# A change to a kernel

A Trainium2 kernel in raw Bass. Each change is traced through the code before it is run; then its result is given, and at the end why.

## The inputs

The reference program's inputs, by name, type and shape:

~~~text
L0_attn_x: float32 [8, 256, 256]
L0_attn_Wq: float32 [256, 2048]
L0_attn_bq: float32 [2048]
L0_attn_Wk: float32 [256, 512]
L0_attn_bk: float32 [512]
L0_attn_Wv: float32 [256, 512]
L0_attn_bv: float32 [512]
L0_attn_Wo: float32 [2048, 256]
L0_attn_bo: float32 [256]
L0_ffn_router_w: float32 [64, 256]
L0_ffn_w1: float32 [64, 96, 256]
L0_ffn_v1: float32 [64, 96, 256]
L0_ffn_w2: float32 [64, 96, 256]
~~~

## The kernel

This version passes the check below. Parts that the changes do not touch are left out, as marked.

~~~python
import concourse.bass as bass
from concourse import mybir
from contextlib import ExitStack, contextmanager
import numpy as np
B, S, D = 8, 256, 256
P = 128
T = B * S
TILES = T // P
KD = D // P
H, DH, KV = 16, 128, 4
G = H // KV
E, F, C = 64, 96, 32
EG = 4
GROUPS = E // EG
ROW = D + E
BLOCKS = 4
BT = T // BLOCKS
EPS = 1e-5
SCALE = 1.0 / float(np.sqrt(DH))
LOWEST = -3.0e38
ROOT_BITS = float(0x5f3759df)
STEPS = 16
WORK_PER_BLOCK = KV * (G + 1) + KD + STEPS + 4 + 2
CHUNK = 256
CHUNKS = T // CHUNK
PARTS = 4
PG = GROUPS // PARTS
SPLITS = KD + 2 + 2
class Tally:
    def __init__(self, sem):
        self.sem, self.fixed, self.turn = sem, 0, None
    def add(self, n=1):
        self.fixed += n
        return self.now()
    def now(self, back=0):
        value = self.fixed - back
        return value if self.turn is None else self.turn + value
@contextmanager
def turns(engine, count, rates):
    with engine.Fori(0, count) as i:
        before = [t.fixed for t, _ in rates]
        for t, per in rates:
            t.turn = i * per
        yield i
        for (t, per), was in zip(rates, before):
            assert t.fixed - was == per, (t.fixed - was, per)
    for t, per in rates:
        t.fixed += per * (count - 1)
        t.turn = None
def macaron_kernel(nc, x_in, wq_in, bq_in, wk_in, bk_in, wv_in, bv_in, wo_in, bo_in, router_in, up_in, down_in, out):
    f32, f32r, i32, u32 = mybir.dt.float32, mybir.dt.float32r, mybir.dt.int32, mybir.dt.uint32
    ALU, ACT, AX = mybir.AluOpType, mybir.ActivationFunctionType, mybir.AxisListType
    ds = bass.ds
    table = nc.dram_tensor("token_table", (T + 1, ROW), f32).ap()
    ctx = ExitStack()
    with ctx:
        def sem(name):
            return ctx.enter_context(nc.semaphore(name))
        def sb(stack, name, shape, dt=f32):
            return stack.enter_context(nc.sbuf_tensor(name, shape, dt))
        x = sb(ctx, "x", [P, TILES, D])
        ident = sb(ctx, "ident", [P, P])
        token_of_column = sb(ctx, "token_of_column", [P, CHUNK])
        token_i32 = sb(ctx, "token_i32", [P, CHUNK], i32)
        quadrant = sb(ctx, "quadrant", [P, EG])
        router_w = sb(ctx, "router_w", [P, KD, E])
        bq = sb(ctx, "bq", [P, H])
        bk = sb(ctx, "bk", [P, KV])
        bv = sb(ctx, "bv", [P, KV])
        bo = sb(ctx, "bo", [P, KD])
        warmed = sb(ctx, "warmed", [P, 1])
        stats = sb(ctx, "stats", [P, TILES, 6])
        ln = sb(ctx, "ln", [P, 6, TILES])
        mean, rstd = ln[:, 0, :], ln[:, 1, :]
        slot_token = sb(ctx, "slot_token", [P, GROUPS])
        slot_index = sb(ctx, "slot_index", [P, GROUPS], u32)
        slot_weight = sb(ctx, "slot_weight", [P, GROUPS])
        held_token = sb(ctx, "held_token", [P, GROUPS])
        last_token = sb(ctx, "last_token", [P, 2])
        limit = sb(ctx, "limit", [1, 1], i32)
        zero_row = sb(ctx, "zero_row", [1, ROW])
        UP, DOWN = EG * KD * 2 * F, EG * D
        def homes(stack, name, count):
            ups, downs = sb(stack, f"up_{name}", [P, count, UP]), sb(stack, f"down_{name}", [F, count, DOWN])
            return [(ups[:, n, :].rearrange("p (j k f) -> p j k f", j=EG, k=KD), downs[:, n, :].rearrange("f (j d) -> f j d", j=EG),
                     sem(f"loaded_{name}{n}")) for n in range(count)]
        with ExitStack() as lent:
            homes_q = homes(lent, "q", 4)
        wq = [sb(ctx, f"wq_{n}", [P, KD, H * DH], f32r) for n in ("hi", "lo")]
        wk = [sb(ctx, f"wk_{n}", [P, KD, KV * DH], f32r) for n in ("hi", "lo")]
        wv = [sb(ctx, f"wv_{n}", [P, KD, KV * DH], f32r) for n in ("hi", "lo")]
        with ExitStack() as lent:
            homes_o = homes(lent, "o", 3)
        wo = [sb(ctx, f"wo_{n}", [P, H, D], f32r) for n in ("hi", "lo")]
        moe = ExitStack()
        with moe:
            with ExitStack() as ring:
                homes_r = homes(ring, "r", 3)
            with ExitStack() as ring:
                onehot = sb(ring, "onehot", [P, PARTS, PG, CHUNK], f32r)
                sb(ring, "rest_of_homes", [P, 3 * (UP + DOWN) - GROUPS * CHUNK])
                router = ExitStack()
                with router:
                    xn = sb(router, "xn", [P, TILES, D])
                    xnT = sb(router, "xnT", [P, 2, 2, KD, P])
# ... lines 106 to 108 left out
                    struck = sb(router, "struck", [P, TILES, E])
                    chosen = sb(router, "chosen", [P, TILES // 2, 2, E])
                    expw = sb(router, "expw", [P, TILES, E])
                    wsum = sb(router, "wsum", [P, 2, TILES])
                    exp8 = sb(router, "exp8", [P, TILES, 8])
                    key_i32 = sb(router, "key_i32", [P, T // 2], i32)
                    key_of_column = sb(router, "key_of_column", [P, T // 2])
                    keys = sb(router, "keys", [P, T // 2])
                    best = sb(router, "best", [P, C])
                    merged = sb(router, "merged", [E, 2 * C])
                    slot_keys = sb(router, "slot_keys", [E, C])
                    pieces = [sb(router, f"piece{n}", [P, 2048]) for n in range(3)]
                experts = ExitStack()
                with experts:
                    slots = sb(experts, "slots", [P, 4, ROW])
                    slotsT = sb(experts, "slotsT", [P, 2, KD, P])
                    gate = sb(experts, "gate", [P, 2, F])
                    hidden = sb(experts, "hidden", [P, 2, F])
                    hiddenT = sb(experts, "hiddenT", [F, 2, P])
                    weight4 = sb(experts, "weight4", [P, 2, EG])
                    y_parts = sb(experts, "y_parts", [P, GROUPS, 2, D], f32r)
                    with ExitStack() as ring:
                        homes_e = homes(ring, "e", 3)
                    sumT = sb(experts, "sumT", [P, KD, T])
                    wo_piece = sb(experts, "wo_piece", [P, 2048])
                    sb(experts, "rest_of_homes_e", [P, 3 * (UP + DOWN) - KD * T - 2048])
        with ExitStack() as attention:
            xn4 = sb(attention, "xn4", [P, 4, D])
            xT = [sb(attention, f"xT_{n}", [P, KD, BT], f32r) for n in ("hi", "lo")]
            q = [sb(attention, f"q_{n}", [P, 2, G, BT], f32r) for n in ("hi", "lo")]
            k = [sb(attention, f"k_{n}", [P, 2, BT], f32r) for n in ("hi", "lo")]
            v = [sb(attention, f"v_{n}", [P, 4, KV * DH], f32r) for n in ("hi", "lo")]
            probs = sb(attention, "probs", [P, 2, 4, S])
            probsT = [sb(attention, f"probsT_{n}", [P, 2, 2, S], f32r) for n in ("hi", "lo")]
            o = [sb(attention, f"o_{n}", [P, 2, 2, S], f32r) for n in ("hi", "lo")]
            yT = sb(attention, "yT", [P, KD, BT])
            negmax = sb(attention, "negmax", [P, 2, 4])
            rowsum = sb(attention, "rowsum", [P, 2, 4])
            rowinv = sb(attention, "rowinv", [P, 2, 4])
        bank = [ctx.enter_context(nc.psum_tensor(f"bank{n}", [P, 512], f32)) for n in range(8)]
        sums_ps = [[bank[4], bank[6], bank[7], bank[3]], [bank[0], bank[1], bank[2], bank[5]]]
        scores_ps, probsT_ps, work_ps, out_ps = bank[0:2], bank[2:4], bank[4:6], bank[6:8]
        x_loaded = [sem(f"x_loaded{n}") for n in range(4)]
        small_loaded = sem("small_loaded")
        piece_loaded = [sem(f"piece_loaded{n}") for n in range(5)]
        weights_high = sem("weights_high")
        weights_split = sem("weights_split")
        bq_scaled = sem("bq_scaled")
        constants = sem("constants")
        key_raw = sem("key_raw")
        key_ready = sem("key_ready")
        setup_link = sem("setup_link")
        link = sem("dve_link")
        zero_stored = sem("zero_stored")
        xn_ready = sem("xn_ready")
# ... lines 164 to 170 left out
        shifted = sem("shifted")
        exps = sem("exps")
        chosen_ready = sem("chosen_ready")
        scaled_ready = sem("scaled_ready")
        shifted8 = sem("shifted8")
        winv_ready = sem("winv_ready")
        weights_ready = sem("weights_ready")
        chosenT_raw = sem("chosenT_raw")
        first_ready = sem("first_ready")
        slot_raw = sem("slot_raw")
        slot_ready = sem("slot_ready")
        table_written = sem("table_written")
        gathered = [sem(f"gathered{n}") for n in range(4)]
        slotsT_raw = sem("slotsT_raw")
        slotsT_ready = sem("slotsT_ready")
        up_done = sem("up_done")
        gate_ready = sem("gate_ready")
        hidden_ready = sem("hidden_ready")
        hiddenT_raw = sem("hiddenT_raw")
        hiddenT_ready = sem("hiddenT_ready")
        down_done = sem("down_done")
        weight_ready = sem("weight_ready")
        y_high = sem("y_high")
        down_free = sem("down_free")
        onehot_free = [sem(f"onehot_free{n}") for n in range(2)]
# ... lines 196 to 225 left out
        AHEAD = [len(homes_r + homes_o), len(homes_q + homes_r + homes_o)]
        last_of_e = [max(g for g in range(GROUPS) if layer_homes[layer][g] in homes_e) for layer in range(2)]
        def home(layer, g):
            return layer_homes[layer][g]
        def loads_before(layer, g):
            place = home(layer, g)[2]
            return sum(home(l, n)[2] is place for l in range(2) for n in range(GROUPS) if (l, n) <= (layer, g))
        def halves(t, n):
            return [w[:, n * H // 2:(n + 1) * H // 2, :] for w in t]
        splits = [(pieces[kd][:], wq_in[kd * P:kd * P + P, :], [(pieces[kd][:], *[w[:, kd, :] for w in wq])], SCALE) for kd in range(KD)]
        both = pieces[2][:].rearrange("p (w k n) -> p w k n", w=2, k=KD)
        splits.append((None, None, [(both[:, n], *[w[:] for w in t]) for n, t in enumerate((wk, wv))], 1.0))
        wide = wo_piece[:].rearrange("p (h d) -> p h d", d=D)
        for n in range(2):
            splits.append((wide, wo_in[n * T // 2:(n + 1) * T // 2, :].rearrange("(h p) d -> p h d", p=P),
                           [(wide, *halves(wo, n))], 1.0))
        def place(n):
            return n // 4 % KV, n % 4 // 2, n % 2
        first_fills = [("xT", 0, 0), ("xT", 1, 0), ("k", 0, 0), ("q", 0, 0), ("q", 1, 0), ("v", 0, 0),
                       ("v", 1, 0), ("q", 2, 0), ("q", 3, 0)]
        SCORES_AT = 6
        def fills(n, last):
            if last and n >= 12:
                return []
            kv = (n // 4 + 1) % KV
            r = n % 4
            more = [("k", 0, kv), ("q", 0, kv)] if r == 0 else [("q", r, kv)]
            if n == 11 and not last:
                more += [("xT", h, 0) for h in range(KD)]
            tile = {14: 0, 15: 1, 0: 2, 16: 2, 1: 3}.get(n)
            if tile is not None:
                more.append(("v", tile, 0))
            return more
        def each_chunk(engine, most, run):
            def two(pair):
                for n in range(2):
                    c = pair * 2 + n
                    with engine.If(most >= c * CHUNK):
                        run(c, bank[n])
            two(0)
            with engine.If(most >= 2 * CHUNK):
                with engine.Fori(1, CHUNKS // 2) as pair:
                    two(pair)
        block = ctx.enter_context(nc.Block())
        @block.sync
        def _(sp):
            for n in range(4):
                sp.dma_start(x[:, 4 * n:4 * n + 4, :],
                             x_in[512 * n:512 * n + 512, :].rearrange("(a p) d -> p a d", p=P)).then_inc(x_loaded[n], 16)
            for dst, src in ((router_w, router_in), (bq, bq_in), (bk, bk_in), (bv, bv_in), (bo, bo_in)):
                sp.dma_start(dst[:], src).then_inc(small_loaded, 16)
            for n in range(KD):
                sp.dma_start(splits[n][0], splits[n][1]).then_inc(piece_loaded[n], 16)
            for n, src in enumerate((wk_in, wv_in)):
                sp.dma_start(both[:, n], src.rearrange("(k p) n -> p k n", p=P)).then_inc(piece_loaded[2], 16)
            xn_seen, weights_seen, downs_seen = Tally(xn_ready), Tally(weights_ready), Tally(down_done)
            def load(layer, g):
                up_home, down_home, loaded = home(layer, g)
                sp.dma_start(up_home, up_in[g * P:g * P + P, :].rearrange("p (j k f) -> p j k f", j=EG, k=KD)).then_inc(loaded, 16)
                sp.dma_start(down_home, down_in[g * F:g * F + F, :].rearrange("f (j d) -> f j d", j=EG)).then_inc(loaded, 16)
            def expert_layer(layer):
                rows = table[0:T, :].rearrange("(h p b) e -> h p b e", h=2, p=P)
                for n in range(4):
                    sp.wait_ge(xn_ready, xn_seen.add(4))
                    for half in range(2):
                        sp.dma_start(rows[half, :, 2 * n:2 * n + 2, 0:D],
                                     xn[:, 4 * n + half:4 * n + half + 3:2, :]).then_inc(table_written, 16)
                sp.wait_ge(weights_ready, weights_seen.add())
                for half in range(2):
                    sp.dma_start(rows[half, :, :, D:ROW],
                                 expw[:, half:TILES:2, :]).then_inc(table_written, 16)
                sp.wait_ge(slot_ready, 2 * layer + 2)
                if layer == 0:
                    sp.wait_ge(weights_split, 4)
                sp.wait_ge(gathered[3], 16 * (GROUPS // 4 * layer + 1))
                groups, loads = ((5, 4), (2, 1))[layer]
                before = downs_seen.now()
                for g in range(AHEAD[layer], GROUPS):
                    earlier = [n for n in range(g) if home(layer, n) is home(layer, g)]
                    after = max([(g - AHEAD[layer]) * groups // loads] + [n + 1 for n in earlier])
                    if after:
                        sp.wait_ge(down_done, before + after)
                    if layer == 0 and g == GROUPS - 3:
                        assert earlier[-1] >= last_of_e[0]
                        sp.dma_start(splits[3][0], splits[3][1]).then_inc(piece_loaded[3], 16)
                    load(layer, g)
                downs_seen.add(GROUPS)
            for g in range(AHEAD[0]):
                load(0, g)
            expert_layer(0)
            sp.wait_ge(weights_split, 5)
            sp.dma_start(splits[4][0], splits[4][1]).then_inc(piece_loaded[4], 16)
            sp.wait_ge(work_ready, len(first_fills) + len(fills(0, False)) + 1 + (BLOCKS - 1) * (WORK_PER_BLOCK - 2)
                       + sum(len(fills(n, True)) + 1 for n in range(1, 11)) + len(fills(11, True)))
            for g in range(len(homes_q)):
                load(1, g)
            sp.wait_ge(attention_done, 1)
            for g in range(len(homes_q), AHEAD[1]):
                load(1, g)
            expert_layer(1)
            sp.wait_ge(limit_ready, 2)
            most = nc.sync.value_load(limit[0:1, 0:1], min_val=0, max_val=T)
            with nc.sync.If(most >= T // 2):
                sp.wait_ge(late_final[1], B // 2)
            result = out.rearrange("(b h p) d -> h p b d", h=2, p=P)
            sp.dma_start(result[1], x[:, 1:TILES:2, :]).then_inc(out_stored, 16)
            for m in range(B // 2):
                sp.wait_ge(x_final, B // 2 + m + 1)
                sp.dma_start(result[0, :, 2 * m:2 * m + 2, :], x[:, 4 * m:4 * m + 3:2, :]).then_inc(out_stored, 16)
            sp.wait_ge(out_stored, 16 * (1 + B // 2))
        @block.gpsimd
        def _(pool):
            nc.gpsimd.memset(ident[:], 0.0).then_inc(setup_link, 1)
            nc.gpsimd.iota(token_i32[:], pattern=[[1, CHUNK]], base=0, channel_multiplier=0).then_inc(setup_link, 1)
            nc.gpsimd.memset(zero_row[:], 0.0).then_inc(setup_link, 1)
            pool.wait_ge(setup_link, 3)
            nc.gpsimd.affine_select(out=ident[:], in_=ident[:], compare_op=ALU.not_equal, fill=1.0, base=0,
                                    pattern=[[-1, P]], channel_multiplier=1).then_inc(constants, 1)
            nc.gpsimd.tensor_copy(token_of_column[:], token_i32[:]).then_inc(constants, 1)
            pool.wait_ge(constants, 2)
            pool.dma_start(table[T:T + 1, :], zero_row[0:1, :]).then_inc(zero_stored, 16)
            raw, tops, exp_seen = Tally(key_raw), Tally(top8_ready), Tally(exps)
            scales = Tally(scaled_ready)
            masks, inv, slot_seen = Tally(chosen_ready), Tally(winv_ready), Tally(slot_ready)
            written = Tally(table_written)
            moved, weighed = Tally(slotsT_raw), Tally(weight_ready)
            def expert_layer(layer):
                for half in range(2):
                    nc.gpsimd.iota(key_i32[64 * half:64 * half + 64, :], pattern=[[-1, 4], [-1024, 2], [-8, P]],
                                    base=T - 4 * half, channel_multiplier=0).then_inc(key_raw, 1)
                    pool.wait_ge(key_raw, raw.add())
                nc.gpsimd.tensor_copy(key_of_column[:], key_i32[:]).then_inc(key_ready, 1)
                pool.wait_ge(top8_ready, tops.add(4))
                nc.gpsimd.tensor_tensor(expw[:], logits[:], top8[:, :, 0:1].to_broadcast([P, TILES, E]),
                                        ALU.subtract).then_inc(shifted, 1)
                pool.wait_ge(exps, exp_seen.add(2))
                pool.wait_ge(winv_ready, inv.add())
                nc.gpsimd.tensor_tensor(expw[:], expw[:], wsum[:, 1, :].unsqueeze(2).to_broadcast([P, TILES, E]),
                                        ALU.mult).then_inc(scaled_ready, 1)
                pool.wait_ge(chosen_ready, masks.add(4))
                pool.wait_ge(scaled_ready, scales.add())
                nc.gpsimd.tensor_tensor(
                    expw[:].rearrange("p (h i) e -> p h i e", h=2), expw[:].rearrange("p (h i) e -> p h i e", h=2),
                    chosen[:].rearrange("p i h e -> p h i e"), ALU.mult).then_inc(weights_ready, 1)
                pool.wait_ge(slot_ready, slot_seen.add(2))
                pool.wait_ge(table_written, written.add(160))
                pool.wait_ge(zero_stored, 16)
                for g in range(GROUPS):
                    if g >= 4:
                        pool.wait_ge(slotsT_raw, moved.add())
                        pool.wait_ge(weight_ready, weighed.add())
                    nc.gpsimd.indirect_dma_start(
                        out=slots[:, g % 4, :], out_offset=None, in_=table[:, :],
                        in_offset=bass.IndirectOffsetOnAxis(ap=slot_index[:, g:g + 1], axis=0),
                    ).then_inc(gathered[g % 4], 16)
                moved.add(4)
                weighed.add(4)
                pool.wait_ge(down_done, GROUPS * layer + last_of_e[layer] + 1)
                nc.gpsimd.memset(sumT[:], 0.0).then_inc(sumT_zeroed, 1)
            def split_low(n):
                for m, (whole, hi, lo) in enumerate(splits[n][2]):
                    pool.wait_ge(weights_high, sum(len(p[2]) for p in splits[:n]) + m + 1)
                    nc.gpsimd.tensor_tensor(lo, whole, hi.bitcast(f32), ALU.subtract).then_inc(weights_split, 1)
            expert_layer(0)
            for n in range(3, 5):
                split_low(n)
            pool.wait_ge(attention_done, 1)
            expert_layer(1)
        @block.scalar
        def _(act):
            xnT_seen, logits_seen, shift_seen = Tally(xnT_raw), Tally(logits_raw), Tally(shifted)
            logitsT_seen = Tally(logitsT_raw)
            sT_seen, up_seen, hT_seen, down_seen = Tally(slotsT_raw), Tally(up_done), Tally(hiddenT_raw), Tally(down_done)
            weight_seen = Tally(weight_ready)
            def slot_step(s, parity, nxt, cur, prev):
                if prev:
                    act.wait_ge(hiddenT_raw, hT_seen.add())
                    nc.scalar.copy(hiddenT[:, 1 - parity, :], bank[5 - parity][0:F, 0:P]).then_inc(hiddenT_ready, 1)
                if nxt:
                    act.wait_ge(slotsT_raw, sT_seen.add())
                    nc.scalar.copy(slotsT[:, 1 - parity, :, :].rearrange("p k t -> p (k t)"),
                                   bank[1 - parity][:, 0:KD * P]).then_inc(slotsT_ready, 1)
                if cur:
                    act.wait_ge(up_done, up_seen.add())
                    nc.scalar.activation(gate[:, parity, :], bank[2 + parity][:, 0:F], ACT.Silu).then_inc(gate_ready, 1)
                if prev:
                    act.wait_ge(weight_ready, weight_seen.add())
                    act.wait_ge(down_done, down_seen.add())
                    nc.scalar.activation(y_parts[:, ds(s - 1, 1), 0, :].rearrange("p a d -> p (a d)"), bank[7 - parity][:, 0:D],
                                         ACT.Identity, scale=slot_weight[:, ds(s - 1, 1)]).then_inc(y_high, 1)
            def warm(function):
                nc.scalar.activation(warmed[:], bo[:, 0:1], function)
            def expert_layer(layer):
                if layer == 0:
                    warm(ACT.Exp)
                def copies(i, parity, before=True):
                    for pair in range(2):
                        act.wait_ge(xnT_raw, xnT_seen.add())
                        nc.scalar.copy(xnT[:, pair].rearrange("p t k c -> p (t k c)"), bank[pair][:]).then_inc(xnT_ready, 1)
                    if before:
                        copy_logits(i - 1)
                    act.wait_ge(logitsT_raw, logitsT_seen.add())
                    nc.scalar.copy(logitsT[:], bank[3 + parity][0:E, :]).then_inc(logitsT_ready, 1)
                def copy_logits(i):
                    act.wait_ge(logits_raw, logits_seen.add())
                    nc.scalar.copy(logits[:, 4 * i:4 * i + 4, :].rearrange("p t e -> p (t e)"),
                                   bank[2][:, 0:4 * E]).then_inc(logits_ready, 1)
                for i in range(4):
                    copies(i, i % 2, i > 0)
                copy_logits(3)
                if layer == 0:
                    split_high(2)
                act.wait_ge(shifted8, layer + 1)
                nc.scalar.activation(exp8[:], exp8[:], ACT.Exp).then_inc(exps, 1)
                act.wait_ge(shifted, shift_seen.add())
                nc.scalar.activation(expw[:], expw[:], ACT.Exp).then_inc(exps, 1)
                warm(ACT.Silu)
                act.wait_ge(slotsT_raw, sT_seen.add())
                nc.scalar.copy(slotsT[:, 0, :, :].rearrange("p k t -> p (k t)"), bank[0][:, 0:KD * P]).then_inc(slotsT_ready, 1)
                slot_step(0, 0, True, True, False)
                with turns(nc.scalar, 3, [(hT_seen, 4), (sT_seen, 4), (up_seen, 4), (weight_seen, 4), (down_seen, 4)]) as i:
                    for u in range(4):
                        slot_step(i * 4 + 1 + u, (1 + u) % 2, True, True, True)
                for s in range(13, GROUPS + 1):
                    slot_step(s, s % 2, s < GROUPS - 1, s < GROUPS, True)
                if layer == 0:
                    split_high(3)
                act.wait_ge(limit_ready, layer + 1)
                act.wait_ge(sumT_zeroed, layer + 1)
                most = nc.scalar.value_load(limit[0:1, 0:1], min_val=0, max_val=T)
                def keep(c, sums):
                    act.wait_ge(onehot_free[layer], c * PARTS + 2 * PARTS)
                    nc.scalar.copy(sumT[:, :, c * CHUNK:c * CHUNK + CHUNK] if isinstance(c, int) else
                                   sumT[:, :, ds(c * CHUNK, CHUNK)],
                                   sums[:].rearrange("p (k t) -> p k t", k=KD)).then_inc(sum_free[layer], 1)
                each_chunk(nc.scalar, most, keep)
                nc.scalar.drain().then_inc(sumT_ready, 1)
            def split_high(n):
                act.wait_ge(piece_loaded[n], 16 * (2 if splits[n][0] is None else 1))
                for whole, hi, _ in splits[n][2]:
                    nc.scalar.activation(hi, whole, ACT.Copy, scale=splits[n][3]).then_inc(weights_high, 1)
# ... lines 467 to 472 left out
            uses = [0]
            def take_high(dst, bias=None):
                act.wait_ge(work_ready, work_seen.add())
                src = work_ps[uses[0] % 2]
                uses[0] += 1
                src = src[:] if dst.ndim == 2 else src[:].rearrange("p (h s) -> p h s", h=2)
                if bias is None:
                    nc.scalar.copy(dst, src).then_inc(work_high, 1)
                else:
                    nc.scalar.activation(dst, src, ACT.Identity, bias=bias).then_inc(work_high, 1)
            def take_fill(what, n, kv):
                if what == "k":
                    take_high(k[0][:, kv % 2, :], bk[:, kv:kv + 1])
                elif what == "q":
                    take_high(q[0][:, kv % 2, n, :], bq[:, G * kv + n:G * kv + n + 1])
                else:
                    take_high((xT if what == "xT" else v)[0][:, n, :])
            def exps_of(n, head):
                act.wait_ge(scores_ready, scores_seen.add())
                act.wait_ge(negmax_ready, max_seen.add())
                for qt in range(2):
                    t = 2 * head + qt
                    nc.scalar.activation(probs[:, n % 2, t, :], scores_ps[head][:, qt * S:qt * S + S], ACT.Exp,
                                         bias=negmax[:, n % 2, t:t + 1],
                                         accum_out=rowsum[:, n % 2, t:t + 1]).then_inc(exp_ready, 1)
            def output():
                act.wait_ge(y_raw, y_seen.add())
                for d in range(KD):
                    nc.scalar.activation(yT[:, d, :], out_ps[d][:], ACT.Identity, bias=bo[:, d:d + 1]).then_inc(yT_ready, 1)
# ... lines 502 to 538 left out
        def _(dve):
            linked = Tally(link)
            def tie(ins):
                ins.then_inc(link, 1)
                dve.wait_ge(link, linked.add())
            nc.vector.sem_inc(down_free, 2)
            tie(nc.vector.memset(quadrant[:], 0.0))
# ... lines 546 to 556 left out
            def spread(tiles):
                for a in tiles:
                    last = nc.vector.bn_stats(stats[:, a, :], x[:, a, :])
                return last
            def moment_steps(a, b):
                even, odd = stats[:, a:b, 1], stats[:, a:b, 4]
                mean_, rstd_, half_gap, gap2, var = (ln[:, n, a:b] for n in range(5))
                def after_last(op, *args):
                    dve.wait_ge(link, linked.now())
                    op(*args).then_inc(link, 1)
                    linked.add()
# ... lines 568 to 580 left out
            def moments(a, b):
                for step in moment_steps(a, b):
                    step()
                dve.wait_ge(link, linked.now())
            def normalise(a, b):
                for a in range(a, b):
                    nc.vector.tensor_scalar(xn[:, a, :], x[:, a, :], mean[:, a:a + 1], rstd[:, a:a + 1],
                                            ALU.subtract, ALU.mult).then_inc(xn_ready, 1)
            def slot_step(s, parity, u, cur, prev):
                if cur:
                    dve.wait_ge(gathered[u], arrived[u].add(16))
                    tie(nc.vector.tensor_tensor(weight4[:, parity, :], slots[:, u, ds(s + D, EG, step=GROUPS)],
                                                quadrant[:], ALU.mult))
                    nc.vector.tensor_reduce(slot_weight[:, ds(s, 1)], weight4[:, parity, :], AX.X, ALU.add).then_inc(weight_ready, 1)
                    dve.wait_ge(gate_ready, gates_seen.add())
                    nc.vector.tensor_tensor(hidden[:, parity, :], gate[:, parity, :], bank[2 + parity][:, F:2 * F],
                                            ALU.mult).then_inc(hidden_ready, 1)
                if prev:
                    dve.wait_ge(y_high, high_seen.add())
                    nc.vector.scalar_tensor_tensor(
                        y_parts[:, ds(s - 1, 1), 1, :].rearrange("p a d -> p (a d)"), bank[7 - parity][:, 0:D],
                        slot_weight[:, ds(s - 1, 1)],
                        y_parts[:, ds(s - 1, 1), 0, :].rearrange("p a d -> p (a d)").bitcast(f32),
                        ALU.mult, ALU.subtract).then_inc(down_free, 1)
            def expert_layer(layer):
                for n in range(4):
# ... lines 607 to 617 left out
                    nc.vector.tensor_scalar(chosen[:, n % 2 * 4:n % 2 * 4 + 4, n // 2, :], struck[:, 4 * n:4 * n + 4, :],
                                            0.99 * LOWEST, None, ALU.is_lt).then_inc(chosen_ready, 1)
                dve.wait_ge(key_ready, key_seen.add())
                for n in range(2):
# ... lines 622 to 625 left out
                for n in range(C // 8):
# ... lines 627 to 629 left out
                    if n == 0:
                        dve.wait_ge(exps, 2 * layer + 1)
                        tie(nc.vector.tensor_reduce(wsum[:, 0, :], exp8[:], AX.X, ALU.add))
                        tie(nc.vector.reciprocal(wsum[:, 1, :], wsum[:, 0, :]))
                        nc.vector.tensor_scalar(wsum[:, 1, :], wsum[:, 1, :], 0.5, None, ALU.mult).then_inc(winv_ready, 1)
                nc.vector.tensor_copy(merged[:, 0:C], best[0:E, :])
                tie(nc.vector.tensor_copy(merged[:, C:2 * C], best[E:P, :]))
# ... lines 637 to 642 left out
                dve.wait_ge(slot_raw, slot_seen.add())
                for dst in (slot_token, slot_index):
                    nc.vector.tensor_scalar(dst[:], bank[4][:, 0:GROUPS], -1.0, float(T), ALU.mult, ALU.add).then_inc(slot_ready, 1)
                dve.wait_ge(slot_ready, 2 * layer + 2)
                tie(nc.vector.scalar_tensor_tensor(held_token[:], slot_token[:], float(T), slot_token[:], ALU.is_lt, ALU.mult))
                nc.vector.tensor_reduce(last_token[:, 0:1], held_token[:], AX.X, ALU.max).then_inc(last_token_ready, 1)
                if layer == 0:
                    split_low(2)
                slot_step(0, 0, 0, True, False)
                dve.wait_ge(last_token_raw, layer + 1)
                tie(nc.vector.reduce_max(last_token[0:1, 1:2], bank[5][0:1, 0:P], AX.X))
                nc.vector.tensor_copy(limit[:], last_token[0:1, 1:2]).then_inc(limit_ready, 1)
                with turns(nc.vector, 3, [(linked, 4), (gates_seen, 4), (high_seen, 4)] + [(t, 16) for t in arrived]) as i:
                    for u in range(4):
                        slot_step(i * 4 + 1 + u, (1 + u) % 2, (1 + u) % 4, True, True)
                for s in range(13, GROUPS + 1):
                    slot_step(s, s % 2, s % 4, s < GROUPS, True)
                dve.wait_ge(limit_ready, layer + 1)
                most = nc.vector.value_load(limit[0:1, 0:1], min_val=0, max_val=T)
                def mark(c, _):
                    dve.wait_ge(sum_link[layer], c + 1)
                    for part in range(PARTS):
                        dve.wait_ge(onehot_free[layer], c * PARTS + part + 1)
                        nc.vector.tensor_tensor(
                            onehot[:, part, :, :], token_of_column[:].unsqueeze(1).to_broadcast([P, PG, CHUNK]),
                            slot_token[:, PG * part:PG * part + PG].unsqueeze(2).to_broadcast([P, PG, CHUNK]),
                            ALU.is_equal).then_inc(onehot_ready[layer], 1)
                    dve.wait_ge(onehot_ready[layer], c * PARTS + PARTS)
                    nc.vector.tensor_scalar(slot_token[:], slot_token[:], -float(CHUNK), None,
                                            ALU.add).then_inc(sum_link[layer], 1)
                each_chunk(nc.vector, most, mark)
                with nc.vector.If(most >= T // 2):
                    for m in range(B // 2):
                        dve.wait_ge(late_raw[layer], m + 1)
# ... lines 677 to 679 left out
            def add_sums(half, m):
                xa = x[:, 4 * m + half:4 * m + half + 3:2, :]
                return nc.vector.tensor_tensor(xa, xa, sums_ps[half][m][:].rearrange("p (a d) -> p a d", a=2), ALU.add)
            def add_early(m):
                dve.wait_ge(sums_raw, sums_seen.add())
                add_sums(0, m).then_inc(x_final, 1)
            def split_low(n):
                dve.wait_ge(weights_high, sum(len(p[2]) for p in splits[:n + 1]))
                for whole, hi, lo in splits[n][2]:
                    nc.vector.scalar_tensor_tensor(lo, whole, splits[n][3], hi.bitcast(f32), ALU.mult,
                                                   ALU.subtract).then_inc(weights_split, 1)
            def first_keys(n):
                return slot_keys[:, 8 * n:8 * n + 8]
# ... lines 693 to 712 left out
            dve.wait_ge(small_loaded, 80)
            nc.vector.tensor_scalar(bq[:], bq[:], SCALE, None, ALU.mult).then_inc(bq_scaled, 1)
            dve.wait_ge(bq_scaled, 1)
            high_work, pT_high = Tally(work_high), Tally(probsT_high)
            scores_seen, exp_seen, y_seen = Tally(scores_ready), Tally(exp_ready), Tally(y_ready)
            uses, taken = [0], Tally(work_taken)
            def normalise_tokens(i):
                for t in range(4):
                    a = i * 4 + t if isinstance(i, int) else i * 4 + (t + 4)
                    last = nc.vector.tensor_scalar(xn4[:, t, :], x[:, ds(a, 1), :].rearrange("p a d -> p (a d)"),
                                                   mean[:, ds(a, 1)], rstd[:, ds(a, 1)], ALU.subtract, ALU.mult)
                last.then_inc(xn4_ready, 1)
            def take_low(hi, lo, bias=None):
                dve.wait_ge(work_high, high_work.add())
                src = work_ps[uses[0] % 2]
                uses[0] += 1
                src = src[:] if hi.ndim == 2 else src[:].rearrange("p (h s) -> p h s", h=2)
                if bias is None:
                    nc.vector.tensor_tensor(lo, src, hi.bitcast(f32), ALU.subtract).then_inc(work_taken, 1)
                else:
                    nc.vector.scalar_tensor_tensor(lo, src, bias, hi.bitcast(f32), ALU.add, ALU.subtract).then_inc(work_taken, 1)
                taken.add()
            def take_fill(what, n, kv):
                if what == "k":
                    take_low(*[t[:, kv % 2, :] for t in k], bk[:, kv:kv + 1])
                elif what == "q":
                    take_low(*[t[:, kv % 2, n, :] for t in q], bq[:, G * kv + n:G * kv + n + 1])
                else:
                    take_low(*[t[:, n, :] for t in (xT if what == "xT" else v)])
            def maxima(n):
                for head in range(2):
                    dve.wait_ge(scores_ready, scores_seen.add())
                    nc.vector.reduce_max(negmax[:, n % 2, 2 * head:2 * head + 2],
                                         scores_ps[head][:].rearrange("p (t s) -> p t s", t=2), AX.X,
                                         negate=True).then_inc(negmax_ready, 1)
            def normalise_probs(n):
                dve.wait_ge(exp_ready, exp_seen.add(4))
                tie(nc.vector.reciprocal(rowinv[:, n % 2, :], rowsum[:, n % 2, :]))
                for t in range(4):
                    last = nc.vector.tensor_scalar(probs[:, n % 2, t, :], probs[:, n % 2, t, :],
                                                   rowinv[:, n % 2, t:t + 1], None, ALU.mult)
                last.then_inc(probs_ready, 1)
# ... lines 755 to 767 left out
            def chores(count):
                while between and count:
                    between.pop(0)()
                    count -= 1
            def step(n, i=None, last=False):
                kv, bb, hp = place(n)
                if not (last and n == 15):
# ... lines 775 to 807 left out
            while between:
                between.pop(0)()
            with turns(nc.vector, BLOCKS - 1, [(linked, 16), (high_work, WORK_PER_BLOCK - 2), (taken, WORK_PER_BLOCK), (pT_high, 32),
                                               (scores_seen, 32), (exp_seen, 64), (y_seen, 2)]) as i:
                for n in range(1, STEPS + 1):
                    step(n, i)
            for n in range(1, STEPS):
                step(n, last=True)
            moments(0, TILES - 4)
            last = output(BLOCKS - 1)
# ... lines 818 to 826 left out
        def _(pe):
            mm = nc.tensor.matmul
            xn_seen, xnT_seen, logits_taken = Tally(xn_ready), Tally(xnT_ready), Tally(logits_ready)
            chosen_seen, keys_seen = Tally(chosen_ready), Tally(first_ready)
            arrived = [Tally(s) for s in gathered]
            sT_seen, hidden_seen, hT_seen = Tally(slotsT_ready), Tally(hidden_ready), Tally(hiddenT_ready)
            free_seen, logitsT_seen = Tally(down_free), Tally(logitsT_ready)
            def transpose_slots(s, parity, u):
                pe.wait_ge(gathered[u], arrived[u].add(16))
                for kd in range(KD):
                    last = nc.tensor.transpose(bank[parity][:, kd * P:kd * P + P],
                                               slots[:, u, kd * P:kd * P + P], ident[:])
                last.then_inc(slotsT_raw, 1)
            def slot_step(layer, s, parity, nxt, cur, prev):
                if prev:
                    pe.wait_ge(hidden_ready, hidden_seen.add())
                    nc.tensor.transpose(bank[5 - parity][0:F, 0:P], hidden[:, 1 - parity, :], ident[:]).then_inc(hiddenT_raw, 1)
                if nxt:
                    transpose_slots(s + 1, 1 - parity, (s + 1) % 4)
                if cur:
                    pe.wait_ge(slotsT_ready, sT_seen.add())
                    up_home, _, loaded = home(layer, s)
                    pe.wait_ge(loaded, 32 * loads_before(layer, s))
                    for kd in range(KD):
                        for j in range(EG):
                            last = mm(bank[2 + parity][32 * j:32 * j + 32, 0:2 * F], slotsT[:, parity, kd, 32 * j:32 * j + 32],
                                      up_home[:, j, kd, :], start=kd == 0, stop=kd == KD - 1, tile_position=(0, 32 * j))
                    last.then_inc(up_done, 1)
                if prev:
                    pe.wait_ge(hiddenT_ready, hT_seen.add())
                    down_home = home(layer, s - 1)[1]
                    pe.wait_ge(down_free, free_seen.add())
                    for j in range(EG):
                        last = mm(bank[7 - parity][32 * j:32 * j + 32, 0:D], hiddenT[:, 1 - parity, 32 * j:32 * j + 32],
                                  down_home[:, j, :], start=True, stop=True, tile_position=(0, 32 * j))
                    last.then_inc(down_done, 1)
            def expert_layer(layer):
                def logits_of(n):
                    pe.wait_ge(logitsT_ready, logitsT_seen.add())
                    if logits_taken.now() > 0:
                        pe.wait_ge(logits_ready, logits_taken.now())
                    for t in range(4):
                        last = nc.tensor.transpose(bank[2][:, t * E:t * E + E], logitsT[:, t * P:t * P + P], ident[0:E, 0:E])
                    last.then_inc(logits_raw, 1)
                    logits_taken.add()
                def transpose_tokens(u):
                    pe.wait_ge(xn_ready, xn_seen.add(2))
                    for t in range(2):
                        for kd in range(KD):
                            c = (2 * t + kd) * P
                            last = nc.tensor.transpose(bank[u % 2][:, c:c + P], xn[:, 2 * u + t, kd * P:kd * P + P], ident[:])
                    last.then_inc(xnT_raw, 1)
# ... lines 879 to 913 left out
                def sum_chunk(c, sums):
                    pe.wait_ge(sum_free[layer], c + 1)
                    for part in range(PARTS):
                        pe.wait_ge(onehot_ready[layer], c * PARTS + part + 1)
                        for g in range(PG):
                            for low in range(2):
                                for kd in range(KD):
                                    last = mm(sums[:, kd * CHUNK:kd * CHUNK + CHUNK],
                                              y_parts[:, PG * part + g, low, kd * P:kd * P + P], onehot[:, part, g, :],
                                              start=part == g == low == kd == 0,
                                              stop=low == 1 and PG * part + g == GROUPS - 1, skip_group_check=True)
                        last.then_inc(onehot_free[layer], 1)
# ... lines 926 to 928 left out
                def back(half, signal):
                    for m in range(B // 2):
                        for n in range(2):
                            for kd in range(KD):
                                c = n * D + kd * P
                                last = nc.tensor.transpose(sums_ps[half][m][:, c:c + P], columns[:, kd, half, 2 * m + n, :], ident[:])
                        last.then_inc(signal, 1)
                with nc.tensor.If(most >= T // 2):
                    back(1, late_raw[layer])
                back(0, sums_raw)
            pe.wait_ge(constants, 2)
            pe.wait_ge(small_loaded, 80)
            expert_layer(0)
# ... lines 942 to 945 left out
            def work(*needed):
                back = min([1] + [uses[0] - last_use[what] for what in needed])
                if issued.turn is not None or issued.fixed > back:
                    pe.wait_ge(work_taken, issued.now(back=back))
                issued.add()
                uses[0] += 1
                return work_ps[(uses[0] - 1) % 2]
            def three(dst, w, m, start, stop, shared=False):
                mm(dst, w[0], m[0], start=start, stop=False, skip_group_check=shared)
                mm(dst, w[0], m[1], start=False, stop=False, skip_group_check=shared)
                return mm(dst, w[1], m[0], start=False, stop=stop, skip_group_check=shared)
            def on_chip(what):
                pe.wait_ge(work_taken, issued.now(back=uses[0] - last_use[what]))
# ... lines 959 to 985 left out
            def transpose_probs(n):
                pe.wait_ge(probs_ready, probs_seen.add())
                for head in range(2):
                    for qt in range(2):
                        for c in range(2):
                            last = nc.tensor.transpose(probsT_ps[head][:, c * S + qt * P:c * S + qt * P + P],
                                                       probs[:, n % 2, 2 * head + qt, c * P:c * P + P], ident[:])
                    last.then_inc(probsT_raw, 1)
            def output_product(n):
                kv, bb, hp = place(n)
                on_chip("o")
                for d in range(KD):
                    for head in range(2):
                        last = three(out_ps[d][:, bb * S:bb * S + S], [a[:, G * kv + 2 * hp + head, d * P:d * P + P] for a in wo],
                                     [a[:, n % 2, head, :] for a in o], n % STEPS == 0 and head == 0, n % STEPS == STEPS - 1 and head == 1,
                                     shared=True)
                if n % STEPS == STEPS - 1:
                    last.then_inc(y_raw, 1)
            def output():
                pe.wait_ge(yT_ready, yT_seen.add(KD))
                for pair in range(2):
                    ps = work()
                    for t in range(2):
                        for d in range(KD):
                            c = (2 * pair + t) * P
                            last = nc.tensor.transpose(ps[:, t * D + d * P:t * D + d * P + P], yT[:, d, c:c + P], ident[:])
                    last.then_inc(y_ready, 1)
# ... lines 1013 to 1055 left out
def kernel(L0_attn_x, L0_attn_Wq, L0_attn_bq, L0_attn_Wk, L0_attn_bk, L0_attn_Wv, L0_attn_bv, L0_attn_Wo, L0_attn_bo,
# ... lines 1057 to 1059 left out
    def arr(a):
        return np.ascontiguousarray(a)
# ... lines 1062 to 1074 left out
    args = [nc.dram_tensor(n, a.shape, mybir.dt.from_np(a.dtype), kind="ExternalInput").ap() for n, a in arrays.items()]
    result = nc.dram_tensor("out", (T, D), mybir.dt.float32, kind="ExternalOutput").ap()
# ... lines 1077 to 1080 left out
~~~

## The check

Each version is built for the chip and then run in the instruction-level simulator with its race detector on. The run must end, and the outputs must be finite and agree with the reference within bounds. A version can fail by a data race, a semaphore race, a deadlock, NaN or inf, wrong values, a read of memory that it has not written, or a refusal by the build. The simulator fills memory that was never written with NaN and refuses most reads of bytes that still belong to an earlier tile.

## Change 1, to the kernel above

~~~diff
--- before.py
+++ after.py
@@ -22,6 +22,7 @@
 STEPS = 16
 WORK_PER_BLOCK = KV * (G + 1) + KD + STEPS + 4 + 2
 CHUNK = 256
+RING = 8
 CHUNKS = T // CHUNK
 PARTS = 4
 PG = GROUPS // PARTS
@@ -61,7 +62,6 @@
         x = sb(ctx, "x", [P, TILES, D])
         ident = sb(ctx, "ident", [P, P])
         token_of_column = sb(ctx, "token_of_column", [P, CHUNK])
-        token_i32 = sb(ctx, "token_i32", [P, CHUNK], i32)
         quadrant = sb(ctx, "quadrant", [P, EG])
         router_w = sb(ctx, "router_w", [P, KD, E])
         bq = sb(ctx, "bq", [P, H])
@@ -118,9 +118,11 @@
                     merged = sb(router, "merged", [E, 2 * C])
                     slot_keys = sb(router, "slot_keys", [E, C])
                     pieces = [sb(router, f"piece{n}", [P, 2048]) for n in range(3)]
+                with ExitStack() as setup:
+                    token_i32 = sb(setup, "token_i32", [P, CHUNK], i32)
                 experts = ExitStack()
                 with experts:
-                    slots = sb(experts, "slots", [P, 4, ROW])
+                    slots = sb(experts, "slots", [P, RING, ROW])
                     slotsT = sb(experts, "slotsT", [P, 2, KD, P])
                     gate = sb(experts, "gate", [P, 2, F])
                     hidden = sb(experts, "hidden", [P, 2, F])
@@ -180,7 +182,7 @@
         slot_raw = sem("slot_raw")
         slot_ready = sem("slot_ready")
         table_written = sem("table_written")
-        gathered = [sem(f"gathered{n}") for n in range(4)]
+        gathered = [sem(f"gathered{n}") for n in range(RING)]
         slotsT_raw = sem("slotsT_raw")
         slotsT_ready = sem("slotsT_ready")
         up_done = sem("up_done")
@@ -297,7 +299,7 @@
                 sp.wait_ge(slot_ready, 2 * layer + 2)
                 if layer == 0:
                     sp.wait_ge(weights_split, 4)
-                sp.wait_ge(gathered[3], 16 * (GROUPS // 4 * layer + 1))
+                sp.wait_ge(gathered[3], 16 * (GROUPS // RING * layer + 1))
                 groups, loads = ((5, 4), (2, 1))[layer]
                 before = downs_seen.now()
                 for g in range(AHEAD[layer], GROUPS):
@@ -371,15 +373,15 @@
                 pool.wait_ge(table_written, written.add(160))
                 pool.wait_ge(zero_stored, 16)
                 for g in range(GROUPS):
-                    if g >= 4:
+                    if g >= RING:
                         pool.wait_ge(slotsT_raw, moved.add())
                         pool.wait_ge(weight_ready, weighed.add())
                     nc.gpsimd.indirect_dma_start(
-                        out=slots[:, g % 4, :], out_offset=None, in_=table[:, :],
+                        out=slots[:, g % RING, :], out_offset=None, in_=table[:, :],
                         in_offset=bass.IndirectOffsetOnAxis(ap=slot_index[:, g:g + 1], axis=0),
-                    ).then_inc(gathered[g % 4], 16)
-                moved.add(4)
-                weighed.add(4)
+                    ).then_inc(gathered[g % RING], 16)
+                moved.add(RING)
+                weighed.add(RING)
                 pool.wait_ge(down_done, GROUPS * layer + last_of_e[layer] + 1)
                 nc.gpsimd.memset(sumT[:], 0.0).then_inc(sumT_zeroed, 1)
             def split_low(n):
@@ -443,10 +445,7 @@
                 act.wait_ge(slotsT_raw, sT_seen.add())
                 nc.scalar.copy(slotsT[:, 0, :, :].rearrange("p k t -> p (k t)"), bank[0][:, 0:KD * P]).then_inc(slotsT_ready, 1)
                 slot_step(0, 0, True, True, False)
-                with turns(nc.scalar, 3, [(hT_seen, 4), (sT_seen, 4), (up_seen, 4), (weight_seen, 4), (down_seen, 4)]) as i:
-                    for u in range(4):
-                        slot_step(i * 4 + 1 + u, (1 + u) % 2, True, True, True)
-                for s in range(13, GROUPS + 1):
+                for s in range(1, GROUPS + 1):
                     slot_step(s, s % 2, s < GROUPS - 1, s < GROUPS, True)
                 if layer == 0:
                     split_high(3)
@@ -652,11 +651,8 @@
                 dve.wait_ge(last_token_raw, layer + 1)
                 tie(nc.vector.reduce_max(last_token[0:1, 1:2], bank[5][0:1, 0:P], AX.X))
                 nc.vector.tensor_copy(limit[:], last_token[0:1, 1:2]).then_inc(limit_ready, 1)
-                with turns(nc.vector, 3, [(linked, 4), (gates_seen, 4), (high_seen, 4)] + [(t, 16) for t in arrived]) as i:
-                    for u in range(4):
-                        slot_step(i * 4 + 1 + u, (1 + u) % 2, (1 + u) % 4, True, True)
-                for s in range(13, GROUPS + 1):
-                    slot_step(s, s % 2, s % 4, s < GROUPS, True)
+                for s in range(1, GROUPS + 1):
+                    slot_step(s, s % 2, s % RING, s < GROUPS, True)
                 dve.wait_ge(limit_ready, layer + 1)
                 most = nc.vector.value_load(limit[0:1, 0:1], min_val=0, max_val=T)
                 def mark(c, _):
@@ -842,7 +838,7 @@
                     pe.wait_ge(hidden_ready, hidden_seen.add())
                     nc.tensor.transpose(bank[5 - parity][0:F, 0:P], hidden[:, 1 - parity, :], ident[:]).then_inc(hiddenT_raw, 1)
                 if nxt:
-                    transpose_slots(s + 1, 1 - parity, (s + 1) % 4)
+                    transpose_slots(s + 1, 1 - parity, (s + 1) % RING)
                 if cur:
                     pe.wait_ge(slotsT_ready, sT_seen.add())
                     up_home, _, loaded = home(layer, s)
~~~

### Trace

1. The hunks in order:
 - `RING = 8` is a new constant.
 - `token_i32` ([P, 256] i32) leaves the permanent tensors for a `setup` stack opened after `router` closes and closed before `experts` opens.
 - `slots` grows from 4 to RING rows of 320 f32.
 - `gathered` becomes eight semaphores.
 - SP's wait on `gathered[3]` uses `GROUPS // RING`.
 - The Pool gather loop uses RING for its threshold, its slot and its final `moved.add` and `weighed.add`.
 - The ACT slot loop is unrolled to `range(1, GROUPS + 1)`.
 - The DVE slot loop is unrolled likewise, with slot `s % RING`.
 - PE's transpose slot becomes `(s + 1) % RING`.

2. Does the ring reuse slots too early? GROUPS = 64/4 = 16. Gathers g = 0..7 issue without a slot wait. g = 8 writes `slots[:, 0]` after `slotsT_raw >= 1` and `weight_ready >= 1`, so PE has transposed slot 0 and DVE has read its weights. g = 11 waits for 4 and 4, and g = 15 for 8 and 8. Then `moved.add(RING)` and `weighed.add(RING)` bring both tallies to 16. Layer 1's g = 8 waits for 17, the first step of that layer. Closed by `pool.wait_ge(slotsT_raw, moved.add())` and its neighbour.

3. Do the gather counts agree? Each semaphore gets two gathers a layer, 32 in total. `gathered[3]` gets 16 at g = 3 and 32 at g = 11. SP waits for 16 in layer 0 and 16*(2+1) = 48 in layer 1, which is g = 3 of layer 1. PE takes step s from `s % 8` with `arrived[u].add(16)`, and its list is built over `gathered`; DVE's list is left out. Two gathers on one semaphore are not in flight together, because g + 8 waits for the transpose, which waited for g. The DMA page of the Trainium skill warns of in-flight DMAs sharing a semaphore; that does not occur here.

4. Do the unrolled loops change work? ACT previously ran s = 1..12 in three trips of four, then 13..16. Now s = 1, 2, ..., 16 run directly, with parity `s % 2`, equal to `(1 + u) % 2`. Step 15 has `nxt` false; step 16 has only `prev`. DVE is the same: s = 8 uses slot 0, s = 15 slot 7, and s = 16 has `cur` false. `ds(s - 1, 1)` with an integer was already used for 13..16. The tallies advance once per step, with no `turn` left set. Nothing is lost here.

5. Does it fit? In f32 per partition, the remaining permanents are 5218. wq, wk and wv are 8192 + 2048 + 2048 and wo is 8192: 20480 in all. The ring region is 7680. Experts: 2560 + 512 + 192 + 192 + 256 + 8 + 8192 + 7680 = 19592. The sum is 52970 words, or 211880 bytes, against about 212,800 (about 208 KiB). That leaves about 900 bytes for padding of a few narrow tensors. The lost 1024 bytes of `token_i32` pay for this. The router total depends on three omitted lines, but router did not grow. The build should accept it.

6. Do the shifted expert buffers meet live router data? `slots` now spans words 0..2560, inside `xn` (0..4096). The gathers follow `table_written` 160 and `slot_ready`, so `xn` has been stored and transposed. `homes_e` moves from 10632 to about 11912, over keys and pieces. SP loads it after `slot_ready` and, in layer 0, `weights_split >= 4`, which covers all four low splits from the three pieces. Those reads are closed.

7. What lies under `token_i32` now? The stack allocator reuses space on exit, as `homes_q` under `wq` shows. `setup` opens where `router` began, so its 1024 bytes are word 0 to 256 of `xn`, exactly tile `xn[:, 0, :]`. Pool writes it: `nc.gpsimd.iota(token_i32[:], ...)`. Pool reads it: `nc.gpsimd.tensor_copy(token_of_column[:], token_i32[:])`, signalling `constants`. DVE writes the same bytes in layer 0: `nc.vector.tensor_scalar(xn[:, a, :], x[:, a, :], mean..., rstd..., ...)` with a = 0. Before the change the two memories were disjoint and no order was needed.

8. What orders them? In the printed lines, `constants` is awaited by Pool (`pool.wait_ge(constants, 2)`) and PE (`pe.wait_ge(constants, 2)`). PE's wait precedes its transposes, but PE's first need of `xn` follows DVE's write through `xn_ready`, so it cannot hold DVE back. SP's `x` loads come with no wait on Pool. `normalise` has no wait of its own, and the diff adds none. Its data needs are `x` and its moments, neither made by Pool. DVE's setup (546 to 556), the `moment_steps` body and the code around layer 0's call are partly left out; a wait there would close it, but no printed purpose calls for one. The engines run independent streams, as the architecture page of the Trainium skill says. DVE being slower, since it awaits a load, is timing and not order.

9. Consequence if DVE wins: Pool would convert f32 bits of `xn` as tokens, or the iota would overwrite tile 0. If Pool wins, values are right, yet both the copy's read and the iota's write remain unordered against DVE's write. The detector looks for that pair.

10. A second place: `wo_piece` shifts from 14728 to 16008 relative to router, ending at 18056. Attention tensors, counted from the ring base, put `negmax`, `rowsum` and `rowinv` at 24576..24600, or 16896..16920 relative to router. The old `wo_piece` ended at 16776 and missed them; the new one covers them. `splits[4]` is loaded after `weights_split >= 5` and Pool's `split_low(4)` reads it. DVE writes `negmax` at the first `maxima`. The waits between these lie partly in omitted lines (`scores`, `step`), so this is a possible second race only.

11. Weighing: counts, loops and space close, and no new wait forms a cycle. The earliest fault met is `token_i32` against `xn[:, 0, :]`, for which no printed line gives an order; the `negmax` overlap comes later and is less sure. The forecast is a data race reported in layer 0 between Pool's token conversion and DVE's first normalised tile, unless an omitted DVE line waits on `constants`.

Verdict before the run: it fails with a data race (chance of passing: 24 in 100).

### Result

The version failed with a data race.

~~~text
RaceCondition: Single-core race (core 0)
WRITE(xn) without proper synchronization with prior op READ(token_i32) which is Pool instruction #10, but this WRITE is only synchronized with Pool instructions through #4.
Prior Instruction I-217 :  PL TensorCopy out=[dt.float32@token_of_column_set:[[256, 128], [1, 256]]] in=[dt.int32@token_i32_set:[[256, 128], [1, 256]]]  update:S[constants]++1
Current Instruction I-1694 : DVE TensorScalarPtr wait:S[dve_link]>=20 out=[dt.float32@xn_set:[[4096, 128], [1, 256]]] in=[dt.float32@x_set:[[4096, 128], [1, 256]], dt.float32@ln_set:[[96, 128], [1, 1]], dt.float32@ln_set+16:[[96, 128], [1, 1]]] op0=AluOpType.subtract reverse0=False op1=AluOpType.mult reverse1=False apply_transpose=False is_tensor_scalar_addr=False is_scalar_tensor_tensor=False is_tensor_tensor_scan=False negate_second_output=False  update:S[xn_ready]++1
~~~

## Trying a fix

Steps 7 and 8 found it: DVE's first `xn` write (I-1694) is ordered only through Pool #4, not #10, the `token_i32` copy (I-217). DVE must await `constants` at 2. Step 10's possible overlap is mended by moving `wo_piece` past `negmax`.

~~~diff
--- before.py
+++ after.py
@@ -133,6 +133,6 @@
                         homes_e = homes(ring, "e", 3)
                     sumT = sb(experts, "sumT", [P, KD, T])
+                    sb(experts, "rest_of_homes_e", [P, 3 * (UP + DOWN) - KD * T - 2048])
                     wo_piece = sb(experts, "wo_piece", [P, 2048])
-                    sb(experts, "rest_of_homes_e", [P, 3 * (UP + DOWN) - KD * T - 2048])
         with ExitStack() as attention:
             xn4 = sb(attention, "xn4", [P, 4, D])
@@ -542,4 +542,5 @@
                 dve.wait_ge(link, linked.add())
             nc.vector.sem_inc(down_free, 2)
+            dve.wait_ge(constants, 2)
             tie(nc.vector.memset(quadrant[:], 0.0))
             for j in range(EG):
~~~

The second `constants` increment follows the copy, and Pool reaches it without DVE, so the wait closes the race without a cycle. The swap puts `wo_piece` at words 17544 to 19592 relative to `router`, past attention's end at 16920, with the total unchanged. It lies under `homes_e`, which SP's wait on `down_done`, checked by the assertion on `last_of_e`, protects before `splits[3]` loads. The remaining risk is the shifted `sumT` against left-out attention lines. Chance of passing: 85 in 100.

The patched version passed the check.

The run confirms that the patched version passes the whole check; it was not run on a chip. The wait cures the fault and keeps the change whole. Standing ahead of DVE's setup, it gives up the overlap of that setup with Pool's constants, although `normalise` is where the order is needed. The `wo_piece` swap takes `wo_piece` off the bytes of `negmax`, `rowsum` and `rowinv`, and no run tested it alone.

## Why change 1 failed

The code and the message decide the case: bytes that two engines share need a semaphore order between the last access of one and the first write of the other. Before the change `token_i32` had bytes of its own, so no order was needed.

The Trainium skill's architecture page calls unsynchronised access to the same memory a real hazard, so a chip could lose tokens or tile 0. Which engine would come first there is not settled by the code, so harm in a given run is unclear (not run).

The trace in hindsight. Steps 7 and 8 decided it, and both hold. Step 8 rested partly on left-out DVE lines; the message settles that no such line orders the pair. Step 10's overlap of `negmax`, `rowsum` and `rowinv` with `wo_piece` is arithmetically real, but whether it was a race depends on left-out lines, and no run names it. The patched version removes that overlap without a word more of space, because `wo_piece` only changes places with `rest_of_homes_e`.

To carry over. When a setup tensor is moved into a closed stack whose space another tensor shares, work out which bytes it now covers and find the semaphores that order the last access by one engine before the first write by the other, in whichever order the two uses come. When a buffer in the same stack grows, recheck every overlap behind it too.
